# A change to a kernel

A Trainium2 kernel in raw Bass. Each change is traced through the code before it is run; then its result is given, and at the end why.

## The inputs

From the reference program:

~~~python
kernel_name = 'mk_early_fusion_embed_d1_tok_img512_r4_e080c5'
~~~

The reference program's inputs, by name, type and shape:

~~~text
x: float32 [16, 32, 32, 29]
x_txt: int32 [16, 77]
L0_tok_W: float32 [29, 128]
L0_txt_pos_table: float32 [512, 128]
L0_txt_nest_table: float32 [16, 128]
L0_txt_seg_table: float32 [8, 128]
L0_txt_W: float32 [384, 128]
L0_attn_kernel: float32 [24, 128, 64]
L0_attn_head_kernel: float32 [512, 128]
L0_ffn_ln_scale: float32 [128]
L0_ffn_ln_bias: float32 [128]
L0_ffn_shared_in_w: float32 [512, 128]
L0_ffn_shared_out_w: float32 [128, 256]
L0_ffn_shared_out_b: float32 [128]
L0_ffn_expert_in_w: float32 [512, 128]
L0_ffn_expert_out_weight: float32 [8, 128, 256]
L0_ffn_expert_out_bias: float32 [8, 128]
L0_ffn_group_gate_w: float32 [2, 128]
L0_ffn_expert_gate_w: float32 [8, 128]
L0_ffn_group_bias: float32 [2]
L0_ffn_expert_bias: float32 [8]
~~~

## The kernel

This version passes the check below. Parts that the changes do not touch are left out, as marked.

~~~python
from contextlib import ExitStack
import numpy as np
import concourse.bass as bass
from concourse import mybir
from concourse.alu_op_type import AluOpType as ALU
F32 = mybir.dt.float32
F32R = mybir.dt.float32r
I32 = mybir.dt.int32
ACT = mybir.ActivationFunctionType
AX = mybir.AxisListType
P = 128
B, HW, F = 16, 1024, 29
TXT = 77
T = HW + TXT
TP = T + 1
IMG = HW // P
NT = IMG + 1
TW = NT * P
D = 128
H, DH = 8, 64
PAIRS = H // 2
CHUNK = 368
CHUNKS = [(0, CHUNK), (CHUNK, CHUNK), (2 * CHUNK, TP - 2 * CHUNK)]
NC = len(CHUNKS)
STEPS = NC * NT
ALL = PAIRS * STEPS
GW = 3 * P
E, EG, HID = 8, 4, 256
KC = HID // P
HALF = H * DH // 2
EPS = 1e-5
NEST, SEG = 16, 8
LANES = 4
SB = 3
NP = 3
PROJ = [4 + j for j in range(NT)]
STATS, TURN, GATE, WEIGHTS = 13, 18, 22, 25
EMBED = 59
MAXROW = 23
STORE = 102
PAUSE = ("pause",)
DIV = 4
def rows(t):
    return P if t < IMG else TXT
def queries(j):
    return P if j < IMG else TP - IMG * P
LOAD = {"v": (48, 0, 36), "qk": (48, 95, 130), "max": (16, 50, 0), "maxrow": (10, 50, 0), "sum": (65, 0, 36),
        "proj": (88, 20, 0), "turn1": (30, 50, 50), "turn2": (30, 0, 50), "gate": (60, 180, 0),
        "count": (30, 0, 50), "up": (48, 60, 20), "upx": (48, 60, 36), "shared": (66, 20, 0),
        "expert": (135, 155, 0), "turnx": (20, 0, 40), "embed": (90, 70, 0)}
STEP = (130, 0, 70)
JOB = {"invert": 63, "scale": 45, "split": 50, "statistics": 90, "moments": 130, "rank": 200, "weights": 200}
EVEN_MAX, EVEN_V, EVEN_POST = (0, 1, 0), (1, 0, 0), (1, 0.5, 0)
def projections(p):
    return [("qk", p, "kq"[n % 2], n // 2) for n in range(2 * NC)]
def maxima(p):
    units, first_need, seen = [], {}, set()
    for n in range(1, 2 * NC):
        c0, cw = CHUNKS[(n - 1) // 2]
        new = [("max", p, i, j, c) for i in range(2) for j in range(NT) for c in range(n // 2 + 1)
               if j * P + queries(j) <= c0 + cw and (i, j, c) not in seen]
        seen |= {u[2:] for u in new}
        first_need[new[0]] = projections(p)[0 if n == 1 else n:n + 1]
        units += new
    return units, first_need
def load(u):
    return LOAD["upx" if u[0] == "up" and u[2:] == (1, u[3], 1) else u[0]]
def plan(attn, post, prep):
    at = [[] for _ in range(ALL)]
    used = [list(STEP) if attn else [0, 0, 0] for _ in range(ALL)]
    def job(s, name):
        used[s][1] += JOB[name]
    def put(s, u):
        at[s].append(u)
        used[s] = [a + b for a, b in zip(used[s], load(u))]
        if u[0] == "sum":
            for part in range(DIV):
                job(s + 1 + part, "invert")
            job(s + 1 + DIV, "scale")
        if load(u) == LOAD["upx"]:
            job(s + 2, "split")
    def fill(units, first, last, weights):
        def weighted(loads):
            return sum(w * x for w, x in zip(weights, loads))
        def place(level):
            s, backlog, places = first, 0, []
            for u in units:
                while s <= last and (u == PAUSE or weighted(used[s]) + backlog >= level):
                    backlog = max(0, backlog + weighted(used[s]) - level)
                    s += 1
                    if u == PAUSE:
                        break
                if s > last:
                    return None
                if u != PAUSE:
                    places.append((s, u))
                    backlog += weighted(load(u))
            return places
        level = 50
        while place(level) is None:
            level += 2
        for s, u in place(level):
            put(s, u)
    if attn:
        for q in range(PAIRS * NC - 1):
            put(NT * (q + 1) + 2, ("sum", q))
    if post:
        put(1, ("sum", PAIRS * NC - 1))
        for j in range(NT):
            put(PROJ[j], ("proj", j))
        for g in range(3):
            job(PROJ[3 * g + 2] + 1, "statistics")
            put(TURN + g, ("turn2", g))
        job(STATS, "moments")
        put(GATE, ("gate",))
        job(GATE + 1, "rank")
        job(WEIGHTS, "weights")
        put(WEIGHTS + 2, ("count",))
    if prep:
        put(EMBED, ("turnx",))
        for g in range(2):
            put(EMBED + 1 + g, ("embed", g))
        for g in range(2):
            job(EMBED + 2 + g, "statistics")
        job(EMBED + 4, "moments")
        for g in range(3):
            put(EMBED + 11 + g, ("turn1", g))
    for p in range(PAIRS):
        if (attn and p < PAIRS - 1) or (prep and p == PAIRS - 1):
            nxt = (p + 1) % PAIRS
# ... lines 131 to 139 left out
        units = []
# ... lines 141 to 147 left out
class Segment:
    def __init__(self, attn, post, prep, before):
        self.attn, self.post, self.prep = attn, post, prep
        self.ends = post
        self.at = plan(attn, post, prep)
        self.before = before
# ... lines 154 to 156 left out
        for units in self.at:
# ... lines 158 to 163 left out
    def after(self, times):
        return [b + times * u for b, u in zip(self.before, self.uses)]
    def value(self, it, u):
        k = self.bank[u]
        return it * self.uses[k] + self.before[k] + self.order[u]
def fusion_kernel(nc, x, x_txt, tok_w, pos, nest, seg, txt_w, attn_w, head_w, ln_scale, ln_bias,
                  sh_in, sh_out, sh_out_b, ex_in, ex_out, ex_out_b, group_w, expert_w,
                  group_b, expert_b, pe_table, out):
    ctx = ExitStack()
    text_dram = nc.dram_tensor("text_rows", (B, TXT, D), F32, kind="Internal").ap()
    resid_dram = nc.dram_tensor("resid_rows", (B, P, NT * D), F32, kind="Internal").ap()
    def sb(stack, name, shape, dt=F32):
        return stack.enter_context(nc.sbuf_tensor(name, shape, dt))
    def sem(name):
        return ctx.enter_context(nc.semaphore(name))
    scores = ctx.enter_context(nc.psum_tensor("scores", [P, SB, 512], F32))
    o_ps = ctx.enter_context(nc.psum_tensor("o_ps", [P, 512], F32))
    work = ctx.enter_context(nc.psum_tensor("work", [P, LANES, 512], F32))
# ... lines 182 to 187 left out
    wo = sb(ctx, "wo", [P, PAIRS, D])
# ... lines 189 to 208 left out
    with ExitStack() as tmp:
# ... lines 210 to 235 left out
        N_ZEROED = 4
        @block.gpsimd
        def _(pool):
            nc.gpsimd.memset(ident[:], 0.0).then_inc(s_pool, 1)
            pool.wait_ge(s_pool, 1)
            nc.gpsimd.affine_select(out=ident[:], in_=ident[:], compare_op=ALU.not_equal, fill=1.0,
                                    base=0, pattern=[[-1, P]], channel_multiplier=1).then_inc(s_pool, 1)
            nc.gpsimd.iota(iota_e[:], pattern=[[1, NEST]], base=0, channel_multiplier=0,
                           allow_small_or_imprecise_dtypes=True).then_inc(s_pool, 1)
        @block.sync
        def _(sp):
# ... lines 247 to 257 left out
            sp.dma_start(attn_raw[:], attn_w.rearrange("a p n -> p a n")).then_inc(raw_loaded, 16)
            sp.dma_start(wo[:], head_w.rearrange("(a p) n -> p a n", p=P)).then_inc(raw_loaded, 16)
            sp.dma_start(ln_cols[:, 0:1], ln_scale.rearrange("(p a) -> p a", a=1)).then_inc(raw_loaded, 16)
            sp.dma_start(ln_cols[:, 1:2], ln_bias.rearrange("(p a) -> p a", a=1)).then_inc(raw_loaded, 16)
# ... lines 262 to 277 left out
        NG = len(groups)
# ... lines 279 to 311 left out
        @block.scalar
        def _(act):
            act.wait_ge(raw_loaded, 16 * 28)
            v = attn_raw[:].rearrange("p (h w) n -> p w h n", w=3)
            nc.scalar.copy(wqk_hi[:, 0], v[:, 0])
            nc.scalar.copy(wqk_hi[:, 1], v[:, 1])
            nc.scalar.copy(wv_hi[:].rearrange("p (h n) -> p h n", h=H), v[:, 2]).then_inc(s_hi, 1)
            for g, group in enumerate(groups):
                act.wait_ge(s_turned, 12 + g)
                w = work[:, g % LANES, :]
                if g < 2:
                    nc.scalar.copy(up_hi[:, g].rearrange("p a n -> p (a n)"), w).then_inc(s_hi, 1)
                    continue
                for i in range(len(group)):
# ... lines 326 to 331 left out
        def _(dve):
# ... lines 333 to 338 left out
            def then(ins):
                done[0] += 1
                ins.then_inc(chain, 1)
                dve.wait_ge(chain, done[0])
            dve.wait_ge(loaded, 16)
            dve.wait_ge(zeroed, N_ZEROED)
# ... lines 345 to 384 left out
            for g in range(4):
                dve.wait_ge(s_turned, 8 + g)
                nc.vector.tensor_tensor(text_h[:, 4 * g:4 * g + 4, :],
                                        work[0:TXT, g, :].rearrange("p (a b) -> p a b", a=4),
                                        base[:].unsqueeze(1).broadcast_to((TXT, 4, D)), ALU.add).then_inc(s_taken, 1)
            for g, group in enumerate(groups):
                dve.wait_ge(s_hi, 2 + g)
                w = work[:, g % LANES, :]
                if g < 2:
                    nc.vector.tensor_tensor(up_lo[:, g].rearrange("p a n -> p (a n)"), w,
                                            up_hi[:, g].rearrange("p a n -> p (a n)"), ALU.subtract).then_inc(s_taken, 1)
                    continue
                for i in range(len(group)):
                    m = 4 * (g - 2) + i
                    e, k = m // KC, m % KC
# ... lines 400 to 407 left out
            nc.vector.tensor_tensor(wv_lo[:].rearrange("p (h n) -> p h n", h=H), v[:, 2],
                                    wv_hi[:].rearrange("p (h n) -> p h n", h=H), ALU.subtract)
    yt_hi = sb(ctx, "yt_hi", [P, TW], F32R)
    yt_lo = sb(ctx, "yt_lo", [P, TW], F32R)
    q_a = [[sb(ctx, f"q_a{r}{i}", [P, TP], F32R) for i in range(2)] for r in range(2)]
    k_a = [[sb(ctx, f"k_a{r}{i}", [P, TP], F32R) for i in range(2)] for r in range(2)]
    q_b = [[sb(ctx, f"q_b{r}{i}", [P, TP], F32R) for i in range(2)] for r in range(2)]
    k_b = [[sb(ctx, f"k_b{r}{i}", [P, TP], F32R) for i in range(2)] for r in range(2)]
    values = sb(ctx, "values", [P, NT, H * DH])
    probs = sb(ctx, "probs", [P, NP, 2, CHUNK])
    sums = sb(ctx, "sums", [P, 2, 2, CHUNK])
    heads_t = sb(ctx, "heads_t", [P, PAIRS, TW])
    part_max = sb(ctx, "part_max", [P, 2 * NT, NC])
    neg_max = sb(ctx, "neg_max", [P, 2 * NT])
    max_rows = sb(ctx, "max_rows", [2 * NT, P], F32R)
    h_in = sb(ctx, "h_in", [P, NT, D])
    h_out = sb(ctx, "h_out", [P, NT, D])
    normed = sb(ctx, "normed", [P, NT * D])
    x_t = normed[:, 0:2 * P]
    counts = sb(ctx, "counts", [P, 12, 32])
    counts_t = sb(ctx, "counts_t", [P, 3 * P])
    flat_hi = sb(ctx, "flat_hi", [P, GW], F32R)
    flat_lo = sb(ctx, "flat_lo", [P, GW], F32R)
    hid = sb(ctx, "hid", [P, 2, KC, GW])
    hid_hi = sb(ctx, "hid_hi", [P, KC, GW], F32R)
# ... lines 433 to 440 left out
    rstd = [sb(ctx, f"rstd_{n}", [P, NT]) for n in range(2)]
    shift = [sb(ctx, f"shift_{n}", [P, NT]) for n in range(2)]
    logits = sb(ctx, "logits", [P, NT, 2 + E])
    g_on = sb(ctx, "g_on", [P, 2, NT])
    e_sel = sb(ctx, "e_sel", [P, NT, EG])
    e_tmp = sb(ctx, "e_tmp", [P, NT, EG])
    e_exp = sb(ctx, "e_exp", [P, NT, EG])
    e_max = sb(ctx, "e_max", [P, NT])
    rank = sb(ctx, "rank", [P, NT, EG])
    beats = sb(ctx, "beats", [P, 3, NT, 3])
    four = sb(ctx, "four", [P, EG])
    den = sb(ctx, "den", [P, 2, NT])
    comb = sb(ctx, "comb", [P, NT, E])
    filled = [sem(f"work_filled{k}") for k in range(LANES)]
    drained = [sem(f"work_drained{k}") for k in range(LANES)]
    x_loaded = sem("x_loaded")
    seeded = sem("seeded")
    resid_stored = sem("resid_stored")
    resid_loaded = sem("resid_loaded")
    out_stored = sem("out_stored")
    max_loaded = sem("max_loaded")
    scores_ready = sem("scores_ready")
    probs_ready = sem("probs_ready")
    probs_used = sem("probs_used")
    sums_done = sem("sums_done")
    heads_out = sem("heads_out")
    heads_scaled = sem("heads_scaled")
    qk_hi = sem("qk_hi")
# ... lines 469 to 484 left out
    PREPARED = 2
# ... lines 486 to 493 left out
    epi = Segment(False, True, False, last.after(1))
    def wait(eng, s, v):
        if not isinstance(v, int) or v > 0:
            eng.wait_ge(s, v)
    def wait_filled(eng, seg, it, u):
        wait(eng, filled[seg.bank[u]], seg.value(it, u))
    def wait_drained(eng, seg, it, *units):
        for k in range(LANES):
            of_bank = [u for u in units if seg.bank[u] == k]
            if of_bank:
                wait(eng, drained[k], seg.value(it, max(of_bank, key=seg.order.get)))
    def wait_bank(eng, seg, it, u, *needed):
        wait(eng, drained[seg.bank[u]], seg.value(it, u) - 1)
        wait_drained(eng, seg, it, *[n for n in needed if seg.bank[n] != seg.bank[u]])
    def run(eng, step):
        def iteration(seg, it, b):
            for s in range(ALL):
                step(seg, it, b, s)
        iteration(pro, 0, -1)
        iteration(first, 0, 0)
        with eng.Fori(1, B - 1) as b:
            iteration(loop, b - 1, b)
        iteration(last, 0, B - 1)
        iteration(epi, 0, B)
    def cut(s):
        return s // STEPS, s % STEPS // NT, s % NT
    def summed(s):
        return (NT - 1) * (s // NT) + max(s % NT, 1)
    block = ctx.enter_context(nc.Block())
    @block.tensor
    def _(pe):
        def needs(u):
            if u in (("v", 0, 0), ("qk", 0, "k", 0)):
                return [("turn1", g) for g in range(3)]
            if u[0] == "max":
                return max_needs.get(u, [])
            if u[0] == "gate":
                return [("turn2", g) for g in range(3)]
            if u[0] == "shared":
                return [("up", u[1] // 3, 0, k, 1) for k in range(KC)] + [("count",)]
            if u[0] == "embed":
                return [("turnx",)]
            return []
        def unit(seg, it, b, u):
            k, kind = seg.bank[u], u[0]
# ... lines 539 to 553 left out
            elif kind == "max":
                _, p, i, j, c = u
                c0, cw = CHUNKS[c]
                n = queries(j)
                mm = nc.tensor.matmul(w[0:n, 0:cw], q_a[p % 2][i][:, j * P:j * P + n],
                                      k_a[p % 2][i][:, c0:c0 + cw], start=True, stop=True)
            elif kind == "maxrow":
                pe.wait_ge(max_ready, PAIRS * b + (u[1] - 1) % PAIRS + 2)
                mm = nc.tensor.transpose(w[0:2 * NT, 0:P], neg_max[:], ident[:])
            elif kind == "sum":
                q = u[1]
                bb = b - 1 if q == PAIRS * NC - 1 else b
                pe.wait_ge(sums_done, (NT - 1) * (PAIRS * NC * bb + q + 1))
                cw = CHUNKS[q % NC][1]
                for i in range(2):
                    mm = nc.tensor.matmul(w[64 * i:64 * i + 64, 0:cw], ones[:], sums[:, q % 2, i, 0:cw],
                                          start=True, stop=True)
            elif kind == "proj":
                j = u[1]
                if j == 0:
                    pe.wait_ge(heads_scaled, PAIRS * NC * b - 1)
                if (j + 1) * P > CHUNKS[-1][0] and j * P <= CHUNKS[-1][0]:
                    pe.wait_ge(heads_scaled, PAIRS * NC * b)
                for p in range(PAIRS):
                    mm = nc.tensor.matmul(w[:, 0:D], heads_t[:, p, j * P:(j + 1) * P], wo[:, p, :],
                                          start=(p == 0), stop=(p == PAIRS - 1))
            elif kind in ("turn1", "turn2"):
                g, n = u[1], int(kind == "turn2")
                item = b - 1 if n else b + 1
                pe.wait_ge(norm_ready[n], NT * item + 3 * g + 3)
                for j in range(3):
                    mm = nc.tensor.transpose(w[:, j * P:(j + 1) * P],
                                             normed[:, (3 * g + j) * P:(3 * g + j + 1) * P], ident[:])
            elif kind == "gate":
                for j in range(NT):
                    mm = nc.tensor.matmul(w[:, j * (2 + E):(j + 1) * (2 + E)], normed[:, j * P:(j + 1) * P],
                                          gate_w[:], start=True, stop=True)
            elif kind == "count":
                pe.wait_ge(counted, b)
                for g in range(3):
                    mm = nc.tensor.transpose(w[:, g * P:(g + 1) * P],
                                             counts[:, 4 * g:4 * g + 4, :].rearrange("p a n -> p (a n)"), ident[:])
            elif kind == "up":
# ... lines 597 to 618 left out
            elif kind == "turnx":
# ... lines 620 to 622 left out
                for g in range(2):
                    mm = nc.tensor.transpose(w[:, g * P:(g + 1) * P],
                                             counts[:, 4 * g:4 * g + 4, :].rearrange("p a n -> p (a n)"), ident[:])
            elif kind == "embed":
                g = u[1]
                mm = nc.tensor.matmul(w, x_t[:, g * P:(g + 1) * P], tok_blocks[:].rearrange("p a n -> p (a n)"),
                                      start=True, stop=True)
            mm.then_inc(filled[k], 1)
        def score(seg, b, s):
            p, c, t = cut(s)
            if s % STEPS == 0:
                pe.wait_ge(max_loaded, 64 * (PAIRS * b + p + 1))
            c0, cw = CHUNKS[c]
            n = rows(t)
            for i in range(2):
                h = 2 * s + i
                wait(pe, probs_ready, 2 * ALL * b + h - SB + 1)
                o = scores[0:n, h % SB, 0:cw]
                nc.tensor.matmul(o, k_a[p % 2][i][:, t * P:t * P + n], q_a[p % 2][i][:, c0:c0 + cw],
                                 start=True, stop=False)
                nc.tensor.matmul(o, k_b[p % 2][i][:, t * P:t * P + n], q_b[p % 2][i][:, c0:c0 + cw],
                                 start=False, stop=True).then_inc(scores_ready, 1)
        def weigh(seg, it, b, s):
            p, c, t = cut(s)
            pe.wait_ge(probs_ready, 2 * (ALL * b + s + 1))
            if s == 0:
                for k in range(LANES):
                    wait(pe, drained[k], it * seg.uses[k] + seg.before[k])
            if s == ALL // 2:
                wait_drained(pe, seg, it, *[("v", 1, j) for j in range(NT)])
            if t == 0:
                wait(pe, heads_out, PAIRS * NC * b + s // NT)
            cw, n = CHUNKS[c][1], rows(t)
            for i in range(2):
                h = 2 * p + i
                mm = nc.tensor.matmul(o_ps[64 * i:64 * i + 64, 0:cw], values[0:n, t, h * DH:(h + 1) * DH],
                                      probs[0:n, s % NP, i, 0:cw], start=(t == 0), stop=(t == NT - 1))
            mm.then_inc(probs_used, 1)
        def step(seg, it, b, s):
            units = seg.at[s]
            if seg.attn:
                score(seg, b, s)
            if s == 0 and seg.ends:
                weigh(seg, it, b - 1, ALL - 1)
            if seg.attn and s > 0:
                early = len(units) // 2 if s % NT else 0
                for u in units[:early]:
                    unit(seg, it, b, u)
                units = units[early:]
                weigh(seg, it, b, s - 1)
            for u in units:
                unit(seg, it, b, u)
        pe.wait_ge(prepared, PREPARED)
        run(pe, step)
    @block.scalar
    def _(act):
        def unit(seg, it, b, u):
            k, kind = seg.bank[u], u[0]
            w = work[:, k, :]
            if kind not in ("v", "qk", "sum", "turn1", "turn2", "count", "up", "turnx") or (kind == "up" and u[4]):
                return
            wait_filled(act, seg, it, u)
            if kind == "v":
                _, half, j = u
                wait(act, probs_used, ALL * b if half else ALL * b + ALL // 2)
                nc.scalar.copy(values[:, j, half * HALF:(half + 1) * HALF], w[:, 0:HALF]).then_inc(drained[k], 1)
            elif kind == "qk":
                _, p, what, c = u
                c0, cw = CHUNKS[c]
                for i in range(2):
                    src = w[64 * i:64 * i + 64, 0:cw]
                    a, z = (k_a, k_a) if what == "k" else (q_a, q_b)
                    nc.scalar.copy(a[p % 2][i][0:64, c0:c0 + cw], src)
                    o = 64 if what == "k" else 0
                    nc.scalar.copy(z[p % 2][i][o:o + 64, c0:c0 + cw], src).then_inc(qk_hi, 1)
            elif kind == "sum":
                q = u[1]
                cw = CHUNKS[q % NC][1]
                nc.scalar.copy(sums[:, q % 2, 0, 0:cw], w[:, 0:cw]).then_inc(drained[k], 1)
            elif kind == "turn1":
                g = u[1]
                nc.scalar.copy(yt_hi[:, g * GW:(g + 1) * GW], w[:, 0:GW]).then_inc(yt_hi_ready, 1)
            elif kind == "turn2":
                g = u[1]
                nc.scalar.activation(normed[:, g * GW:(g + 1) * GW], w[:, 0:GW], ACT.Identity,
                                     bias=ln_cols[:, 1:2], scale=ln_cols[:, 0:1]).then_inc(drained[k], 1)
            elif kind == "count":
                nc.scalar.copy(counts_t[:], w[:, 0:3 * P]).then_inc(drained[k], 1)
            elif kind == "turnx":
                nc.scalar.copy(x_t, w[:, 0:2 * P]).then_inc(drained[k], 1)
            elif kind == "up":
                _, c, path, k2, half = u
                nc.scalar.activation(hid[:, path, k2, :], w[:, 0:GW], ACT.Tanh, scale=0.5).then_inc(tanh_ready, 1)
        def normalise(n, item, src, g):
            act.wait_ge(shift_ready[n], item + 1)
            for j in range(3 * g, 3 * g + 3):
                nc.scalar.activation(normed[:, j * D:(j + 1) * D], src[:, j, :], ACT.Identity,
                                     bias=shift[n][:, j:j + 1], scale=rstd[n][:, j:j + 1]).then_inc(norm_ready[n], 1)
        def heads(seg, it, b, q):
            act.wait_ge(probs_used, ALL * b + NT * (q + 1))
            if q < NC and seg.post:
                wait_filled(act, seg, it, ("proj", 3 * q + 2))
            c0, cw = CHUNKS[q % NC]
            nc.scalar.copy(heads_t[:, q // NC, c0:c0 + cw], o_ps[:, 0:cw]).then_inc(heads_out, 1)
        def step(seg, it, b, s):
            if seg.attn:
                p, c, t = cut(s)
                wait(act, probs_used, ALL * b + s - NP + 1)
                if not isinstance(b, int) or b > 0 or s >= NP:
                    wait(act, sums_done, (NT - 1) * PAIRS * NC * b + summed(s - NP))
                cw, n = CHUNKS[c][1], rows(t)
                for i in range(2):
                    h = 2 * s + i
                    act.wait_ge(scores_ready, 2 * ALL * b + h + 1)
                    nc.scalar.activation(probs[0:n, s % NP, i, 0:cw], scores[0:n, h % SB, 0:cw], ACT.Exp,
                                         scale=DH ** -0.5).then_inc(probs_ready, 1)
                if t == 0 and s > 0:
                    heads(seg, it, b, s // NT - 1)
            if s == 0 and seg.ends:
                heads(seg, it, b - 1, PAIRS * NC - 1)
            if seg.post and s == GATE + 2:
                act.wait_ge(sel_ready, b)
                nc.scalar.activation(e_exp[:], e_sel[:], ACT.Exp).then_inc(sel_exp, 1)
            for u in seg.at[s]:
                unit(seg, it, b, u)
            if seg.post and TURN - 2 <= s <= TURN:
                normalise(1, b - 1, h_out, s - TURN + 2)
            if seg.prep and EMBED + 8 <= s <= EMBED + 10:
                normalise(0, b + 1, h_in, s - EMBED - 8)
            for u in seg.at[s - 1] if s > 0 else []:
                if load(u) == LOAD["upx"]:
                    wait_drained(act, seg, it, u)
                    nc.scalar.copy(hid_hi[:, u[3], :], hid[:, 1, u[3], :]).then_inc(hid_hi_ready, 1)
        act.wait_ge(prepared, PREPARED)
        run(act, step)
    @block.vector
    def _(dve):
        done = [0]
        inverted = {}
        def then(ins):
            done[0] += 1
            ins.then_inc(s_chain, 1)
            dve.wait_ge(s_chain, done[0])
        def unit(seg, it, b, u):
            k, kind = seg.bank[u], u[0]
# ... lines 768 to 794 left out
            elif kind == "maxrow":
                wait(dve, max_loaded, 64 * (PAIRS * b + (u[1] - 1) % PAIRS + 1))
                nc.vector.tensor_copy(max_rows[:], w[0:2 * NT, 0:P]).then_inc(drained[k], 1)
            elif kind == "proj":
                j = u[1]
                dve.wait_ge(resid_loaded, 16 * b)
                nc.vector.tensor_tensor(h_out[:, j, :], w[:, 0:D], h_out[:, j, :], ALU.add).then_inc(drained[k], 1)
            elif kind == "turn1":
                g = u[1]
# ... lines 804 to 806 left out
            elif kind == "gate":
                nc.vector.tensor_tensor(logits[:], w[:, 0:NT * (2 + E)].rearrange("p (a n) -> p a n", a=NT),
                                        gate_b[:].unsqueeze(1).broadcast_to((P, NT, 2 + E)),
                                        ALU.add).then_inc(drained[k], 1)
                wait_drained(dve, seg, it, u)
                choose_group()
# ... lines 813 to 825 left out
            elif kind == "shared":
                t = u[1]
                nc.vector.tensor_tensor(h_out[:, t, :], w[:, 0:D], h_out[:, t, :], ALU.add).then_inc(drained[k], 1)
            elif kind == "expert":
                _, t, g = u
                wait_drained(dve, seg, it, ("expert", t, 0) if g else ("shared", t))
                o = h_out[:, t, :]
                for e in range(EG):
# ... lines 834 to 839 left out
            elif kind == "embed":
                g = u[1]
                wait(dve, seeded, 32 * (b + 2))
                o = h_in[:, 4 * g:4 * g + 4, :].rearrange("p a n -> p (a n)")
                nc.vector.tensor_tensor(o, w, o, ALU.add).then_inc(drained[k], 1)
        def divide(seg, it, b, q, part):
            n = PAIRS * NC * (b - 1 if q == PAIRS * NC - 1 else b) + q
            c0, cw = CHUNKS[q % NC]
            inverse = sums[:, q % 2, 0, :]
            if part == 0:
                wait_drained(dve, seg, it, ("sum", q))
            if part < DIV:
                cols = slice(part * CHUNK // DIV, min((part + 1) * CHUNK // DIV, cw))
                done[0] += 1
                nc.vector.reciprocal(inverse[:, cols], inverse[:, cols]).then_inc(s_chain, 1)
                inverted[q] = done[0]
            else:
                dve.wait_ge(s_chain, inverted[q])
                dve.wait_ge(heads_out, n + 1)
                o = heads_t[:, q // NC, c0:c0 + cw]
                nc.vector.tensor_tensor(o, inverse[:, 0:cw], o, ALU.mult).then_inc(heads_scaled, 1)
        def split_flat(seg, it, c):
            wait_drained(dve, seg, it, ("turn2", c))
            src = normed[:, c * GW:(c + 1) * GW]
            then(nc.vector.tensor_copy(flat_hi[:], src))
            nc.vector.tensor_tensor(flat_lo[:], src, flat_hi[:], ALU.subtract).then_inc(flat_split, 1)
        def statistics(src, tiles):
            for j in tiles:
                ins = nc.vector.bn_stats(stats[:, j, :], src[:, j, :])
            return ins
        def moments(n):
            nc.vector.tensor_tensor(mean2[:], stats[:, :, 1], stats[:, :, 4], ALU.add)
            nc.vector.tensor_tensor(msq[:], stats[:, :, 2], stats[:, :, 5], ALU.add)
            then(nc.vector.tensor_tensor(mdiff[:], stats[:, :, 1], stats[:, :, 4], ALU.subtract))
            nc.vector.tensor_scalar(neg_mean[n][:], mean2[:], -0.5, None, ALU.mult)
            then(nc.vector.scalar_tensor_tensor(out=mdiff[:], in0=mdiff[:], scalar=0.25, in1=mdiff[:],
                                                op0=ALU.mult, op1=ALU.mult))
            ins = nc.vector.scalar_tensor_tensor(out=var[n][:], in0=msq[:], scalar=1.0 / D, in1=mdiff[:],
                                                 op0=ALU.mult, op1=ALU.add)
            then(ins)
            scale, eps = (1.0 + EPS, EPS * EPS) if n else (1.0, EPS)
            nc.vector.tensor_scalar(var[n][:], var[n][:], scale, eps, ALU.mult, ALU.add).then_inc(var_ready[n], 1)
        def choose_group():
            nc.vector.tensor_tensor(g_on[:, 0, :], logits[:, :, 0], logits[:, :, 1], ALU.is_ge)
            then(nc.vector.tensor_tensor(g_on[:, 1, :], logits[:, :, 1], logits[:, :, 0], ALU.is_gt))
            for g, o in ((0, e_tmp), (1, e_sel)):
                ins = nc.vector.tensor_tensor(o[:], logits[:, :, 2 + g * EG:2 + (g + 1) * EG],
                                              g_on[:, g, :].unsqueeze(2).broadcast_to((P, NT, EG)), ALU.mult)
            then(ins)
            then(nc.vector.tensor_tensor(e_sel[:], e_sel[:], e_tmp[:], ALU.add))
            then(nc.vector.tensor_reduce(e_max[:], e_sel[:], AX.X, ALU.max))
        def rank_experts():
            for d in (1, 2, 3):
                nc.vector.tensor_tensor(beats[:, d - 1, :, 0:EG - d], e_sel[:, :, d:], e_sel[:, :, 0:EG - d], ALU.is_gt)
            then(nc.vector.tensor_copy(rank[:], four[:].unsqueeze(1).broadcast_to((P, NT, EG))))
            nc.vector.tensor_tensor(e_sel[:], e_sel[:], e_max[:].unsqueeze(2).broadcast_to((P, NT, EG)),
                                    ALU.subtract).then_inc(sel_ready, 1)
            for d in (1, 2, 3):
                m = beats[:, d - 1, :, 0:EG - d]
                then(nc.vector.tensor_tensor(rank[:, :, 0:EG - d], rank[:, :, 0:EG - d], m, ALU.add))
                then(nc.vector.tensor_tensor(rank[:, :, d:], rank[:, :, d:], m, ALU.subtract))
            then(nc.vector.tensor_scalar(rank[:], rank[:], 1.5, None, ALU.is_lt))
# ... lines 902 to 919 left out
        def step(seg, it, b, s):
            if s == 0:
                if done[0]:
                    nc.vector.sem_clear(s_chain)
                done[0] = 0
            for u in seg.at[s - 2] if s > 1 else []:
                if load(u) == LOAD["upx"]:
                    _, c, _, k2, _ = u
                    dve.wait_ge(hid_hi_ready, 3 * KC * (b - 1) + KC * c + k2 + 1)
                    nc.vector.tensor_tensor(hid_lo[:, k2, :], hid[:, 1, k2, :], hid_hi[:, k2, :],
                                            ALU.subtract).then_inc(hid_split, 1)
            for u in seg.at[s]:
                unit(seg, it, b, u)
            for part in range(DIV + 1):
                for u in seg.at[s - 1 - part] if s > part else []:
                    if u[0] == "sum":
                        divide(seg, it, b, u[1], part)
            if seg.post:
                for g in range(3):
                    if s == PROJ[3 * g + 2] + 1:
                        wait_drained(dve, seg, it, *[("proj", j) for j in range(3 * g, 3 * g + 3)])
                        then(statistics(h_out, range(3 * g, 3 * g + 3)))
                if s == STATS:
                    moments(1)
                if s == TURN + 3:
                    split_flat(seg, it, 0)
                if s == GATE + 1:
                    rank_experts()
                if s == WEIGHTS:
                    weights(b)
            if seg.prep:
                for g in range(2):
                    if s == EMBED + 2 + g:
                        wait_drained(dve, seg, it, ("embed", g))
                        then(statistics(h_in, range(4 * g, 4 * g + 4 + g)))
                if s == EMBED + 4:
                    moments(0)
        nc.vector.sem_clear(s_chain)
        nc.vector.memset(counts[:], 0.0)
        nc.vector.memset(h_in[:, IMG, :], 0.0).then_inc(cleared, 1)
        for r in range(2):
            for i in range(2):
                then(nc.vector.memset(k_b[r][i][64:128, :].bitcast(F32), 0.0))
                nc.vector.memset(k_b[r][i][64:65, :].bitcast(F32), 1.0)
        nc.vector.memset(heads_t[:, :, TP:], 0.0)
        nc.vector.memset(part_max[:], 0.0)
        nc.vector.memset(minus_half[:], -0.5)
        nc.vector.memset(four[:, 0:1], 0.0)
        nc.vector.memset(four[:, 1:2], 1.0)
        nc.vector.memset(four[:, 2:3], 2.0)
        nc.vector.memset(four[:, 3:4], 3.0).then_inc(prepared, 1)
        dve.wait_ge(prepared, PREPARED)
        run(dve, step)
    @block.gpsimd
    def _(pool):
        def root(n, item):
            pool.wait_ge(var_ready[n], item + 1)
            nc.gpsimd.tensor_tensor(rstd[n][:], var[n][:], minus_half[:], ALU.pow).then_inc(rstd_ready[n], 1)
            pool.wait_ge(rstd_ready[n], item + 1)
            nc.gpsimd.tensor_tensor(shift[n][:], neg_mean[n][:], rstd[n][:], ALU.mult).then_inc(shift_ready[n], 1)
        def step(seg, it, b, s):
            if seg.post and s == STATS:
                root(1, b - 1)
            if seg.prep and s == EMBED + 4:
                root(0, b + 1)
            if not seg.attn:
                return
            p, c, t = cut(s)
            if t == 0:
                return
            q = s // NT
            cw, n = CHUNKS[c][1], rows(t)
            pool.wait_ge(probs_ready, 2 * (ALL * b + s + 1))
            acc = sums[0:n, q % 2, :, 0:cw]
            if t == 1:
                if not isinstance(b, int) or b > 0 or q >= 2:
                    pool.wait_ge(heads_scaled, PAIRS * NC * b + q - 1)
                nc.gpsimd.tensor_tensor(acc, probs[:, (s - 1) % NP, :, 0:cw], probs[:, s % NP, :, 0:cw],
                                        ALU.add).then_inc(sums_done, 1)
            else:
                pool.wait_ge(sums_done, (NT - 1) * (PAIRS * NC * b + q) + t - 1)
                nc.gpsimd.tensor_tensor(acc, acc, probs[0:n, s % NP, :, 0:cw], ALU.add).then_inc(sums_done, 1)
        for r in range(2):
            for i in range(2):
                ins = nc.gpsimd.memset(q_b[r][i][64:128, :].bitcast(F32), 0.0)
        ins.then_inc(prepared, 1)
        pool.wait_ge(prepared, PREPARED)
        run(pool, step)
    @block.sync
    def _(sp):
        def wait_then(sem_wait, *args):
            sem_wait(*args)
            sp.sem_inc(sp_passed, 1)
        x_rows = x.rearrange("b h w f -> b (h w) f").rearrange("b (p j) f -> b p j f", j=IMG)
        out_img = out[:, 0:HW, :].rearrange("b (p j) d -> b p j d", j=IMG)
        def seed(n):
            sp.dma_start(h_in[:, 0:IMG, :], pe_table.rearrange("(p j) d -> p j d", j=IMG)).then_inc(seeded, 16)
            sp.dma_start(h_in[0:TXT, IMG, :], text_dram[n]).then_inc(seeded, 16)
        def step(seg, it, b, s):
            if seg.post and s == 0:
                wait_then(sp.wait_ge, resid_stored, 16 * b)
                sp.dma_start(h_out[:].rearrange("p a n -> p (a n)"), resid_dram[b - 1]).then_inc(resid_loaded, 16)
            if seg.prep and s == 30:
                if seg.post:
                    wait_then(wait_drained, sp, seg, it, ("count",))
                sp.dma_start(counts[:, 0:IMG, 0:F], x_rows[b + 1]).then_inc(x_loaded, 16)
                wait_then(wait, sp, norm_ready[0], NT * (b + 1))
                seed(b + 1)
            if seg.prep and s == EMBED + 3:
                wait_then(wait_drained, sp, seg, it, ("embed", 1))
                sp.dma_start(resid_dram[b + 1], h_in[:].rearrange("p a n -> p (a n)")).then_inc(resid_stored, 16)
                wait_then(sp.wait_ge, resid_stored, 16 * (b + 2))
            for u in seg.at[s]:
                if u[0] == "maxrow":
                    wait_then(wait_drained, sp, seg, it, u)
                    for i in range(2):
                        row = q_b[u[1] % 2][i][64:65, :].bitcast(F32)
                        r = i * NT
                        sp.dma_start(row[:, 0:HW].rearrange("p (a n) -> p a n", a=IMG),
                                     max_rows[r:r + IMG, :].bitcast(F32)).then_inc(max_loaded, 16)
                        sp.dma_start(row[:, HW:TP], max_rows[r + IMG:r + NT, 0:TP - HW].bitcast(F32)).then_inc(max_loaded, 16)
            if seg.post and s == STORE:
                wait_then(wait_drained, sp, seg, it, ("expert", NT - 1, 1))
                sp.dma_start(out_img[b - 1], h_out[:, 0:IMG, :]).then_inc(out_stored, 16)
                sp.dma_start(out[b - 1, HW:T, :], h_out[0:TXT, IMG, :]).then_inc(out_stored, 16)
                wait_then(sp.wait_ge, out_stored, 32 * b)
# ... lines 1046 to 1048 left out
_INS = ['x', 'x_txt', 'L0_tok_W', 'L0_txt_pos_table', 'L0_txt_nest_table', 'L0_txt_seg_table', 'L0_txt_W',
# ... lines 1050 to 1053 left out
def position_table():
    position = np.arange(HW, dtype=np.float32)[:, None]
    div_term = np.exp(np.arange(0, D, 2, dtype=np.float32) * np.float32(-np.log(10000.0) / D))
    table = np.zeros((HW, D), dtype=np.float32)
    table[:, 0::2] = np.sin(position * div_term)
    table[:, 1::2] = np.cos(position * div_term)
    return table
def kernel(**inputs):
# ... lines 1062 to 1065 left out
    for name in _INS + ["pe_table"]:
        a = np.ascontiguousarray(inputs[name] if name in inputs else position_table())
        arrays[f"in_{name}_dram"] = a
        args.append(nc.dram_tensor(f"in_{name}_dram", a.shape, mybir.dt.from_np(a.dtype), kind="ExternalInput").ap())
    args.append(nc.dram_tensor("out_0_dram", (B, T, D), F32, kind="ExternalOutput").ap())
# ... lines 1071 to 1074 left out
~~~

## The check

Each version is built for the chip and then run in the instruction-level simulator with its race detector on. The run must end, and the outputs must be finite and agree with the reference within bounds. A version can fail by a data race, a semaphore race, a deadlock, NaN or inf, wrong values, a read of memory that it has not written, or a refusal by the build. The simulator fills memory that was never written with NaN and refuses most reads of bytes that still belong to an earlier tile.

## Change 1, to the kernel above

~~~diff
--- before.py
+++ after.py
@@ -32,7 +32,8 @@
 NEST, SEG = 16, 8
 LANES = 4
 SB = 3
-NP = 3
+NP = 5
+GROUP = 3
 PROJ = [4 + j for j in range(NT)]
 STATS, TURN, GATE, WEIGHTS = 13, 18, 22, 25
 EMBED = 59
@@ -48,7 +49,8 @@
         "proj": (88, 20, 0), "turn1": (30, 50, 50), "turn2": (30, 0, 50), "gate": (60, 180, 0),
         "count": (30, 0, 50), "up": (48, 60, 20), "upx": (48, 60, 36), "shared": (66, 20, 0),
         "expert": (135, 155, 0), "turnx": (20, 0, 40), "embed": (90, 70, 0)}
-STEP = (130, 0, 70)
+SCORE = (66, 0, 70)
+WEIGH = (240, 0, 0)
 JOB = {"invert": 63, "scale": 45, "split": 50, "statistics": 90, "moments": 130, "rank": 200, "weights": 200}
 EVEN_MAX, EVEN_V, EVEN_POST = (0, 1, 0), (1, 0, 0), (1, 0.5, 0)
 def projections(p):
@@ -67,7 +69,10 @@
     return LOAD["upx" if u[0] == "up" and u[2:] == (1, u[3], 1) else u[0]]
 def plan(attn, post, prep):
     at = [[] for _ in range(ALL)]
-    used = [list(STEP) if attn else [0, 0, 0] for _ in range(ALL)]
+    used = [list(SCORE) if attn else [0, 0, 0] for _ in range(ALL)]
+    for s in range(0, ALL, GROUP):
+        if attn:
+            used[s] = [a + w for a, w in zip(used[s], WEIGH)]
     def job(s, name):
         used[s][1] += JOB[name]
     def put(s, u):
@@ -103,7 +108,7 @@
             put(s, u)
     if attn:
         for q in range(PAIRS * NC - 1):
-            put(NT * (q + 1) + 2, ("sum", q))
+            put(NT * (q + 1) + 3, ("sum", q))
     if post:
         put(1, ("sum", PAIRS * NC - 1))
         for j in range(NT):
@@ -416,11 +421,11 @@
     values = sb(ctx, "values", [P, NT, H * DH])
     probs = sb(ctx, "probs", [P, NP, 2, CHUNK])
     sums = sb(ctx, "sums", [P, 2, 2, CHUNK])
-    heads_t = sb(ctx, "heads_t", [P, PAIRS, TW])
+    heads_t = sb(ctx, "heads_t", [P, (PAIRS - 1) * TP + TW])
     part_max = sb(ctx, "part_max", [P, 2 * NT, NC])
     neg_max = sb(ctx, "neg_max", [P, 2 * NT])
     max_rows = sb(ctx, "max_rows", [2 * NT, P], F32R)
-    h_in = sb(ctx, "h_in", [P, NT, D])
+    h_in = heads_t[:, (PAIRS - 1) * TP:].rearrange("p (a n) -> p a n", a=NT)
     h_out = sb(ctx, "h_out", [P, NT, D])
     normed = sb(ctx, "normed", [P, NT * D])
     x_t = normed[:, 0:2 * P]
@@ -447,7 +452,7 @@
     e_exp = sb(ctx, "e_exp", [P, NT, EG])
     e_max = sb(ctx, "e_max", [P, NT])
     rank = sb(ctx, "rank", [P, NT, EG])
-    beats = sb(ctx, "beats", [P, 3, NT, 3])
+    beats = logits[:].rearrange("p a n -> p (a n)")[:, 0:9 * NT].rearrange("p (d a n) -> p d a n", d=3, a=NT)
     four = sb(ctx, "four", [P, EG])
     den = sb(ctx, "den", [P, 2, NT])
     comb = sb(ctx, "comb", [P, NT, E])
@@ -575,7 +580,7 @@
                 if (j + 1) * P > CHUNKS[-1][0] and j * P <= CHUNKS[-1][0]:
                     pe.wait_ge(heads_scaled, PAIRS * NC * b)
                 for p in range(PAIRS):
-                    mm = nc.tensor.matmul(w[:, 0:D], heads_t[:, p, j * P:(j + 1) * P], wo[:, p, :],
+                    mm = nc.tensor.matmul(w[:, 0:D], heads_t[:, p * TP + j * P:p * TP + (j + 1) * P], wo[:, p, :],
                                           start=(p == 0), stop=(p == PAIRS - 1))
             elif kind in ("turn1", "turn2"):
                 g, n = u[1], int(kind == "turn2")
@@ -642,7 +647,7 @@
                                  start=True, stop=False)
                 nc.tensor.matmul(o, k_b[p % 2][i][:, t * P:t * P + n], q_b[p % 2][i][:, c0:c0 + cw],
                                  start=False, stop=True).then_inc(scores_ready, 1)
-        def weigh(seg, it, b, s):
+        def weigh_one(seg, it, b, s):
             p, c, t = cut(s)
             pe.wait_ge(probs_ready, 2 * (ALL * b + s + 1))
             if s == 0:
@@ -658,18 +663,21 @@
                 mm = nc.tensor.matmul(o_ps[64 * i:64 * i + 64, 0:cw], values[0:n, t, h * DH:(h + 1) * DH],
                                       probs[0:n, s % NP, i, 0:cw], start=(t == 0), stop=(t == NT - 1))
             mm.then_inc(probs_used, 1)
+        def weigh(seg, it, b, s):
+            for done in range(s - GROUP, s):
+                weigh_one(seg, it, b, done)
         def step(seg, it, b, s):
             units = seg.at[s]
             if seg.attn:
                 score(seg, b, s)
             if s == 0 and seg.ends:
-                weigh(seg, it, b - 1, ALL - 1)
-            if seg.attn and s > 0:
-                early = len(units) // 2 if s % NT else 0
+                weigh(seg, it, b - 1, ALL)
+            if seg.attn and s > 0 and s % GROUP == 0:
+                early = len(units) // 2
                 for u in units[:early]:
                     unit(seg, it, b, u)
                 units = units[early:]
-                weigh(seg, it, b, s - 1)
+                weigh(seg, it, b, s)
             for u in units:
                 unit(seg, it, b, u)
         pe.wait_ge(prepared, PREPARED)
@@ -722,8 +730,10 @@
             act.wait_ge(probs_used, ALL * b + NT * (q + 1))
             if q < NC and seg.post:
                 wait_filled(act, seg, it, ("proj", 3 * q + 2))
+            if q == (PAIRS - 1) * NC and seg.prep:
+                act.wait_ge(resid_stored, 16 * (b + 2))
             c0, cw = CHUNKS[q % NC]
-            nc.scalar.copy(heads_t[:, q // NC, c0:c0 + cw], o_ps[:, 0:cw]).then_inc(heads_out, 1)
+            nc.scalar.copy(heads_t[:, q // NC * TP + c0:q // NC * TP + c0 + cw], o_ps[:, 0:cw]).then_inc(heads_out, 1)
         def step(seg, it, b, s):
             if seg.attn:
                 p, c, t = cut(s)
@@ -736,9 +746,9 @@
                     act.wait_ge(scores_ready, 2 * ALL * b + h + 1)
                     nc.scalar.activation(probs[0:n, s % NP, i, 0:cw], scores[0:n, h % SB, 0:cw], ACT.Exp,
                                          scale=DH ** -0.5).then_inc(probs_ready, 1)
-                if t == 0 and s > 0:
+                if t == 1 and s > 1:
                     heads(seg, it, b, s // NT - 1)
-            if s == 0 and seg.ends:
+            if s == 1 and seg.ends:
                 heads(seg, it, b - 1, PAIRS * NC - 1)
             if seg.post and s == GATE + 2:
                 act.wait_ge(sel_ready, b)
@@ -856,7 +866,7 @@
             else:
                 dve.wait_ge(s_chain, inverted[q])
                 dve.wait_ge(heads_out, n + 1)
-                o = heads_t[:, q // NC, c0:c0 + cw]
+                o = heads_t[:, q // NC * TP + c0:q // NC * TP + c0 + cw]
                 nc.vector.tensor_tensor(o, inverse[:, 0:cw], o, ALU.mult).then_inc(heads_scaled, 1)
         def split_flat(seg, it, c):
             wait_drained(dve, seg, it, ("turn2", c))
@@ -961,7 +971,6 @@
             for i in range(2):
                 then(nc.vector.memset(k_b[r][i][64:128, :].bitcast(F32), 0.0))
                 nc.vector.memset(k_b[r][i][64:65, :].bitcast(F32), 1.0)
-        nc.vector.memset(heads_t[:, :, TP:], 0.0)
         nc.vector.memset(part_max[:], 0.0)
         nc.vector.memset(minus_half[:], -0.5)
         nc.vector.memset(four[:, 0:1], 0.0)
@@ -1024,10 +1033,12 @@
                     wait_then(wait_drained, sp, seg, it, ("count",))
                 sp.dma_start(counts[:, 0:IMG, 0:F], x_rows[b + 1]).then_inc(x_loaded, 16)
                 wait_then(wait, sp, norm_ready[0], NT * (b + 1))
+                if seg.post:
+                    wait_then(wait_drained, sp, seg, it, *[("proj", j) for j in range(NT)])
                 seed(b + 1)
             if seg.prep and s == EMBED + 3:
                 wait_then(wait_drained, sp, seg, it, ("embed", 1))
-                sp.dma_start(resid_dram[b + 1], h_in[:].rearrange("p a n -> p (a n)")).then_inc(resid_stored, 16)
+                sp.dma_start(resid_dram[b + 1], h_in.rearrange("p a n -> p (a n)")).then_inc(resid_stored, 16)
                 wait_then(sp.wait_ge, resid_stored, 16 * (b + 2))
             for u in seg.at[s]:
                 if u[0] == "maxrow":
~~~

### Trace

1. Hunks in order.
- `NP` goes 3→5 and `GROUP = 3` is new: the probs slots and the PE batching.
- `SCORE`/`WEIGH` replace `STEP`: planner loads, so unit placement.
- `sum` for q<11 moves to step 9(q+1)+3.
- `heads_t` becomes flat, 3·1102+1152 = 4458 columns; `h_in` becomes its columns 3306..4457.
- `beats` becomes a view of 81 of the 90 `logits` columns.
- proj, heads and divide index `heads_t` with pitch TP.
- `weigh` runs three `weigh_one` calls at s%3==0; the early units no longer skip s%9==0.
- ACT `heads` moves from t==0 to t==1 (and from s==0 to s==1), with a new `resid_stored` wait at q==9.
- The zeroing of the `heads_t` tail is removed.
- SP waits for proj drains before `seed`; the resid store uses `h_in.rearrange`.

2. Probs slots. ACT step s waits `ALL * b + s - NP + 1`, which is s-4, so weighing of s-5 is complete: the slot's last reader. For the pool, `summed(s - NP)`: s=5 gives 1, s=13 (s-5=8) gives 8, s=14 (s-5=9) gives 9. At s=0 with b>0, s-5=-5 gives -8+4, and item b-1's step 103 has t=4: it agrees. For b=0 and s<5 no wait is needed.

3. Does batching deadlock PE and ACT? PE at 3k scores first, needing probs_ready 6k-1 (exps through 3k-1), then weighs 3k-3..3k-1. Exp 3k-1 needs count 3k-5, and the weighing at 3k-3 gave 3k-3. Exp 3k+2 needs 3k-2, and the weighing at 3k gives 3k. At a boundary, exps 0 and 1 need ALL·b-4 and -3, and the batch at step 105 supplied 105 of 108; exp 2 needs 106, given by `weigh(seg, it, b - 1, ALL)` at step 0. ALL=108 divides by 3, so nothing is left over; epi runs the same final batch.

4. o_ps. For q=0, tile 8 is weighed at PE step 9 and ACT copies at s=10 after `probs_used` 9. The next write is done=9 in the batch at step 12, where `wait(pe, heads_out, PAIRS * NC * b + s // NT)` asks for 1. At the item end, heads q=11 runs at ACT step 1, and done=0 waits 12b at PE step 3. A batch never spans two chunks, since 9 divides by 3. Closed.

5. Can early units at step 54 block? ACT's v half-0 copy waits for 54 probs_used, given by the batch at step 54, behind the early units. A stall would need the early half to wait for something that stands at or behind that copy on ACT, such as a bank's drain; there are four lanes. The placements come from omitted lines of `plan`, so this stays a small residual. Ordinary early units need ACT's exp s, which needs s-4 ≤ s-3: met.

6. sums. For q=10 the sum sits at 102, reciprocals run at 103..106 and the scale at 107, the last step, so it fits. Job index 102+1+4 = 107 is also in range. The scale's `dve.wait_ge(s_chain, inverted[q])` covers the reciprocals before the clear at s==0. The pool at step 1 waits 12b-1, which is q=10's scale; ACT first needs that pool result at step 5. Scale q=11 comes at step 6, and the pool asks for 12b at step 10. Closed.

7. Overlap of proj j=8. It reads p·1102+1024..p·1102+1151, so pairs 0..2 take 50 columns of the next pair. These columns are lhsT tokens, so only output rows 78..127 change; out stores rows 0..76. Are those columns stable? j≥5 follows heads_scaled 12b, so all pairs are scaled. Pair 0 is no spill target; heads rewrites pairs 1..3 from s=37 on, after heads q=2 waited for filled proj 8.

8. The tail, columns 4408..4457, lost its memset. It is now features 78..127 of h_in tile 8, written by `nc.vector.memset(h_in[:, IMG, :], 0.0)` and by seeding before the first proj (item 1's iteration). No NaN arises there.

9. h_in against pair 3. Seed at step 30 overwrites what proj read: `wait_drained` over all nine proj units orders PE's reads, and heads_scaled orders the ACT and DVE writes before them. In `first`, nothing has used pair 3. In the other direction, heads q=9 writes at s=91. The resid DMA read finishes under `act.wait_ge(resid_stored, 16 * (b + 2))`: pro makes 16 and iteration b makes 16(b+2). The bn_stats reads precede var_ready, then shift_ready, which ACT awaited; normalise reads are on ACT itself at 67..69, and PE's `turn1` waits for `norm_ready[0]` before the fill that ACT awaits. `last` does not prep, so it needs no wait. SP issues that store at step 62, before ACT's step 91: no cycle.

10. Does losing the zeros in h_in rows 77..127 of tile 8 hurt? Heads data fills features 0..77 there. Scores use `rows(8)` = 77 keys, so key 1101 is excluded from the softmax. Max units' matmuls do cover column 1101, but with a layer-normalised finite row, and any shift of the stabiliser would divide out. Rows past 76 are not stored, and gating and experts act per token. Values stay finite.

11. beats. choose_group reads logits under `then` waits before rank_experts writes beats at step 23. Next item's gate writes after those `then` waits. 3·9·3 = 81 fits in 90. Whether `weights` reads logits is left out; no printed line after choose_group does so.

12. Space: +5888 for probs, -600 for heads_t, -4608 for h_in, -324 for beats: +356 bytes per partition. The total cannot be formed. The views are column slices with partitions on dim 0, legal by the Trainium skill's SBUF page.

13. sp_passed gains one increment per post iteration; its readers, if any, are in omitted lines.

14. No printed line leads to a failure. The riskiest new access is the heads write of pair 3 over h_in; the resid_stored wait closes it, and the proj drain wait closes the reverse. The residuals are unseen placement, `weights` and space. The forecast is a pass.

Verdict before the run: it passes the check (chance of passing: 81 in 100).

### Result

The version failed with a data race.

~~~text
RaceCondition: Single-core race (core 0)
WRITE(probs) without proper synchronization with prior op READ(probs) which is PE instruction #1207, but this WRITE is only synchronized with PE instructions through #1204.
Prior Instruction I-2286 :  PE Matmult wait:S[probs_ready]>=R[PE_tmp_2283] out=[dt.float32@o_ps_set:[[512, 64], [1, 366]]] in=[dt.float32@probs_set:[[3680, 128], [1, 366]], dt.float32@values_set+3456:[[4608, 128], [1, 64]]] start_tensor_calc=False stop_tensor_calc=False tile_size=(128, 64) tile_position=(0, 0) 
Current Instruction I-8961 : ACT Activation wait:S[scores_ready]>=R[Activation_tmp_8958] out=[dt.float32@probs_set:[[3680, 128], [1, 368]]] in=[dt.float32@scores_set:[[1536, 128], [1, 368]], 0, 0.125, 0] func=ActivationFunctionType.Exp  update:S[probs_ready]++1
~~~

## Trying a fix

The READ is PE #1207: values offset 3456 = 6·512 + 6·64 and width 366 give step 105, probs slot 0. The WRITE is exp of step 0 in the next item, also slot 0. ACT's wait `ALL * b + s - NP + 1` is 104 there, so it covers steps 0..103, ending at #1204. The wait assumes slots rotate across items, but `s % NP` restarts at 0 and 108 is no multiple of 5; `NP = 5` set this off, and trace step 2 missed it. Steps 1 and 2 meet readers 106 and 107 alike, and the pool count `summed(s - NP)` falls short too. `NP` must divide 108 and leave room for three-step batches. 4 does both and repairs both waits; 6 adds 2944 bytes. The scores and sums rotations divide evenly: 216 by `SB`, 12 sums by 2.

~~~diff
--- before.py
+++ after.py
@@ -33,5 +33,5 @@
 LANES = 4
 SB = 3
-NP = 5
+NP = 4
 GROUP = 3
 PROJ = [4 + j for j in range(NT)]
~~~

At step 0 slot 0 was last used at 104; the wait asks for 105 weighings, and the pool count covers 104. Batching still advances: exp 3k+2 needs 3k-1 weighings, while the batch at 3k gives 3k. At the boundary exp 0 needs 105, already given, and exp 1 gets 106 from `weigh` at step 0. Space shrinks by 2944 bytes. The remaining risk is a fault hidden later, in the shared `heads_t`, `h_in` or left-out `weights`; a pass is likely. Chance of passing: 83 in 100.

The patched version passed the check.

The run confirms that four slots cure the race; the patched version was not run on a chip. It gives up one added slot: ACT may lead the weighing by three steps, not four. The cause's "ending at #1204" is false: step 0's `scores_ready` wait reaches that matmul. "must divide 108" overstates: longer waits would also serve. "alike" is wrong for PE reads 106 and 107, already ordered through the scores.

## Why change 1 failed

An overwrite must be ordered after the last reader of its slot, whichever wait supplies that order. The rule comes from the message and the code. Before the change `NP = 3` divided 108, so counting back `NP` steps found that reader across items too. A chip is exposed as well: the Trainium skill's architecture overview calls unsynchronised access between engines a real hazard. No run on a chip is printed, so corrupted values there are not shown.

The trace in hindsight. Step 2 went wrong: "At s=0 with b>0, s-5=-5 gives -8+4, and item b-1's step 103 has t=4: it agrees." It checked that the wait counts match step 103 and assumed that 103 occupies slot 0. It does not: 103 % 5 = 3. `probs[0:n, s % NP, i, 0:cw]` with ALL = 108 shows this before any run.

The Pool wait is short as well: `summed(-5)` gives 96b-4, while the Pool read of step 105 is counted at 96b-2. The message names the PE read. In the patched version `summed(s - NP)` gives 96b-3 at s=0, which matches step 104, the true last user of slot 0 there.

Step 3 computed the boundary counts 108b-4 and 108b-3 correctly, and that the batch at step 105 supplies 105, but used them for deadlock alone. At kernel steps 1 and 2 the `probs_used` and `sums_done` waits are short in the same way. The PE reads are still ordered there: PE step 0 issues the weighing of 105 to 107 before the scores of step 1, and ACT waits for those scores. The Pool read of step 107 is ordered too: at step 1 the PE unit `("sum", 11)` waits for the last `sums_done` count of the earlier item, and PE issues the scores of step 2 after it.

Step 14's "No printed line leads to a failure" is therefore false; it named the h_in overlay as riskiest, which the results do not bear out. Step 13 is also too wide: the new `wait_then` stands under `if seg.prep and s == 30:`, so `epi`, which has post work but no prep, gains no increment.

To carry over. When a ring's depth changes and its slot index restarts in each outer iteration, check that the depth divides the iteration's step count. If it does not, find the true last user of each slot, on each engine that reads it, for the first few steps, and check that the slot's own wait or another chain of waits orders the overwrite after it.
